# DLRM embedding lookup, pairwise feature interaction and top MLP

A Trainium2 kernel in raw Bass, and a series of changes to it. Each change is traced through the code, then its result is given.

For 512 items, the kernel fetches some embedding tables by one-hot matmuls, with vector and scalar building the one-hot planes and each table split into a high and a low half, and the other tables by indirect DMAs from gpsimd. Gathered rows are transposed on tensor into `turn_ps` and copied into `features`, where picked tables and the bottom output are also placed. For each tile of 128 items, tensor forms Gram matrices in `prod_ps`, vector transposes them into `grams`, scalar cuts bands from them, and `pairs_turn` transposes the bands into `turn_ps`, from which vector copies them into the `pairs` operand. A three-layer MLP then runs in the two PSUM banks of `mlp_ps`, with scalar evacuating each layer. Every order between engines is a hand-written semaphore count, and `w1_sb` is allocated after `onehot_far` has been released, so it reuses that space.

## The inputs

The reference program's inputs, by name, type and shape:

~~~text
r_bottom_output: float32 [512, 128]
ids: int32 [512, 26]
tbl_0: float32 [125000, 128]
tbl_1: float32 [1000, 128]
tbl_2: float32 [1000, 128]
tbl_3: float32 [12500, 128]
tbl_4: float32 [1000, 128]
tbl_5: float32 [1000, 128]
tbl_6: float32 [12500, 128]
tbl_7: float32 [1250, 128]
tbl_8: float32 [12500, 128]
tbl_9: float32 [12500, 128]
tbl_10: float32 [12500, 128]
tbl_11: float32 [1000, 128]
tbl_12: float32 [1250, 128]
tbl_13: float32 [1000, 128]
tbl_14: float32 [1000, 128]
tbl_15: float32 [12500, 128]
tbl_16: float32 [1000, 128]
tbl_17: float32 [12500, 128]
tbl_18: float32 [1250, 128]
tbl_19: float32 [12500, 128]
tbl_20: float32 [12500, 128]
tbl_21: float32 [1250, 128]
tbl_22: float32 [1000, 128]
tbl_23: float32 [1000, 128]
tbl_24: float32 [1000, 128]
tbl_25: float32 [1000, 128]
W_top1: float32 [479, 512]
b_top1: float32 [512]
W_top2: float32 [512, 256]
b_top2: float32 [256]
W_top3: float32 [256, 1]
~~~

## The kernel

This version passes the check below.

~~~python
import concourse.bass as bass
from concourse import mybir
from contextlib import ExitStack
BATCH, DIM, TABLES = 512, 128, 26
FEATURES = TABLES + 1
SLOTS = 32
TILE = 128
TILES = BATCH // TILE
HID1, HID2 = 512, 256
TURN = 4
STRIPS = 4
STRIP_ITEMS = TILE // STRIPS
BANDS = (FEATURES - 1) // 2
FIRSTS_PER_CHUNK = 9
CHUNKS = FEATURES // FIRSTS_PER_CHUNK
CHUNK_ROWS = FIRSTS_PER_CHUNK * BANDS
BIAS_ROW = CHUNK_ROWS
SMALL = [1, 2, 4, 5, 11, 13, 14, 16, 22, 23, 24, 25]
BIG = [7, 12, 18, 21]
BIG_COUPLES = [2, 4]
PICKED = SMALL[:4] + BIG[:2] + SMALL[4:6] + BIG[2:] + SMALL[6:]
PICKS = len(PICKED)
COUPLES = PICKS // 2
GATHERED = [f for f in range(TABLES) if f not in PICKED]
ORDER = PICKED + GATHERED
SMALL_ROWS, BIG_ROWS = 1000, 1250
RPP, BIG_RPP = -(-SMALL_ROWS // 128), -(-BIG_ROWS // 128)
RAWS = 3
WARM_UP = 14
HALF = RPP // 2
FIRST_G = 1 + PICKS
TURNS = [list(range(i, min(i + TURN, FEATURES))) for i in range(FIRST_G, FEATURES, TURN)]
NT = len(TURNS)
def rpp(i):
    return BIG_RPP if i // 2 in BIG_COUPLES else RPP
def places(i):
    half = rpp(i) // 2
    return list(range(half, rpp(i))) + list(range(1, half)) + [0]
def dve_onehots(j):
    return sum((2 if k == 0 else 1) * (rpp(2 * k) - 1) for k in range(j))
def act_onehots(j):
    return sum(2 if k == 0 else 1 for k in range(j))
AFTER_PICK = {2: [(0, 0)], 3: [(0, 1)], 4: [(0, 2)], 5: [(1, 0)], 6: [(1, 1)], 7: [(1, 2)], 9: [(2, 0)], 10: [(2, 1)],
              11: [(2, 2)], 12: [(3, 0)], 13: [(3, 1)], 14: [(3, 2)]}
TAIL_TURNS = [("z", 0), ("z", 1), ("z", 2), ("z", 3)]
TURN_ORDER = [rows for i in range(PICKS) for rows in AFTER_PICK.get(i, [])] + TAIL_TURNS
PLACE = {what: n for n, what in enumerate(TURN_ORDER)}
BY_ACT = [n < len(TURN_ORDER) - len(TAIL_TURNS) for n in range(len(TURN_ORDER))]
COPIES = [BY_ACT[:n + 1].count(BY_ACT[n]) for n in range(len(TURN_ORDER))]
def dlrm_tower(nc, bottom_turned, ids, picked_ids, picked, tables, w1, w2, b2, w3, out):
    f32, f32r, i32 = mybir.dt.float32, mybir.dt.float32r, mybir.dt.int32
    ALU, ACT = mybir.AluOpType, mybir.ActivationFunctionType
    with ExitStack() as ctx:
        def sb(name, shape, dt=f32):
            return ctx.enter_context(nc.sbuf_tensor(name, shape, dt))
        def ps(name, shape):
            return ctx.enter_context(nc.psum_tensor(name, shape, f32))
        def sem(name):
            return ctx.enter_context(nc.semaphore(name))
        ids_all = sb("ids_all", [128, TILES, TABLES], i32)
        ids_wide = [sb(f"ids_wide{i}", [128, 2, BATCH], i32) for i in range(2)]
        row_int = sb("row_int", [128, RPP + BIG_RPP], i32)
        row_of = sb("row_of", [128, RPP + BIG_RPP])
        minus_row = sb("minus_row", [128, RPP + BIG_RPP])
        distance = sb("distance", [128, 2, BATCH])
        table_raw = [sb(f"table_raw{i}", [128, BIG_RPP, DIM]) for i in range(RAWS)]
        table_hi = [sb(f"table_hi{i}", [128, BIG_RPP, DIM], f32r) for i in range(2)]
        table_lo = [sb(f"table_lo{i}", [128, BIG_RPP, DIM], f32r) for i in range(2)]
        onehot = [sb(f"onehot{i}", [128, RPP, 2, BATCH], f32r) for i in range(2)]
        bottom_t = sb("bottom_t", [128, BATCH])
        rows = [sb(f"rows{i}", [128, FEATURES - FIRST_G, DIM]) for i in range(2)]
        features = sb("features", [128, BATCH // 2, FEATURES, 2])
        grams = sb("grams", [128, FEATURES - 1 + BANDS, SLOTS])
        bands = [sb(f"bands{i}", [128, CHUNKS, CHUNK_ROWS]) for i in range(2)]
        pairs = [sb(f"pairs{i}", [128, CHUNKS, TILE]) for i in range(2)]
        ident = sb("ident", [128, 128])
        with nc.sbuf_tensor("onehot_far", [128, BIG_RPP - RPP, 2, BATCH], f32r) as onehot_far:
            pass
        w1_sb = sb("w1_sb", [128, CHUNKS + 1, HID1])
        w2_sb = sb("w2_sb", [128, HID1 // 128, HID2])
        b2_sb = sb("b2_sb", [128, HID2 // 128])
        w3_sb = sb("w3_sb", [128, HID2 // 128])
        h1 = sb("h1", [128, HID1 // 128, TILE])
        h2 = sb("h2", [128, HID2 // 128, TILE])
        y_sb = distance[0:1, 0, :]
        turn_ps = [ps(f"turn_ps{i}", [128, TURN, TILE]) for i in range(2)]
        prod_ps = [ps(f"prod_ps{i}", [128, STRIP_ITEMS, SLOTS]) for i in range(2)]
        mlp_ps = [ps(f"mlp_ps{i}", [128, 4, TILE]) for i in range(2)]
        pick_ps = mlp_ps
        def first_row(i):
            return RPP if rpp(i) > RPP else 0
        def onehot_of(i, c):
            if c < RPP:
                return onehot[i // 2 % 2][:, c, :, :]
            return onehot_far[:, c - RPP, :, :]
        ids_in = sem("ids_in")
        first_wide_in = sem("first_wide_in")
        wide_in = [sem(f"wide_in{i}") for i in range(2)]
        first_half_in = sem("first_half_in")
        first_hi_ready = sem("first_hi_ready")
        first_lo_ready = sem("first_lo_ready")
        table_in = [sem(f"table_in{i}") for i in range(RAWS)]
        bottom_in = sem("bottom_in")
        w1_in = sem("w1_in")
        mlp_in = sem("mlp_in")
        rows_in = [[sem(f"rows_in{i}_{g}") for g in range(NT)] for i in range(2)]
        ident_zero = sem("ident_zero")
        ident_ready = sem("ident_ready")
        row_int_ready = sem("row_int_ready")
        row_of_ready = sem("row_of_ready")
        minus_row_ready = sem("minus_row_ready")
        distance_ready = sem("distance_ready")
        onehot_act = sem("onehot_act")
        hi_ready = sem("hi_ready")
        lo_ready = sem("lo_ready")
        onehot_ready = sem("onehot_ready")
        picked_done = sem("picked_done")
        picks_ready = sem("picks_ready")
        fills_ready = sem("fills_ready")
        warm_ready = sem("warm_ready")
        bottom_ready = sem("bottom_ready")
        turned = sem("turned")
        turn_dve = sem("turn_dve")
        turn_act = sem("turn_act")
        prods_done = sem("prods_done")
        grams_ready = sem("grams_ready")
        bands_ready = sem("bands_ready")
        h1_done = sem("h1_done")
        h1_ready = sem("h1_ready")
        h2_done = sem("h2_done")
        h2_ready = sem("h2_ready")
        y_done = sem("y_done")
        y_ready = sem("y_ready")
        out_done = sem("out_done")
        block = ctx.enter_context(nc.Block())
        @block.sync
        def _(sp):
            sp.dma_start(ids_all[:], ids).then_inc(ids_in, 16)
            sp.dma_start(table_raw[0][:, HALF:RPP, :], picked[0][:, HALF:RPP, :]).then_inc(first_half_in, 16)
            sp.dma_start(table_raw[0][:, 0:HALF, :], picked[0][:, 0:HALF, :]).then_inc(table_in[0], 16)
            sp.dma_start(ids_wide[0][:, 1, :], picked_ids[0][1].partition_broadcast(128)).then_inc(wide_in[0], 16)
            for i in range(1, PICKS):
                if i % 2 == 1 and i + 1 < PICKS:
                    j = (i + 1) // 2
                    if j >= 2:
                        sp.wait_ge(onehot_ready, dve_onehots(j - 1))
                        sp.wait_ge(distance_ready, act_onehots(j - 1))
                    sp.dma_start(ids_wide[j % 2][:], picked_ids[j].partition_broadcast(128)).then_inc(wide_in[j % 2], 16)
                if i >= RAWS:
                    sp.wait_ge(lo_ready, i - RAWS + 1)
                    sp.wait_ge(hi_ready, i - RAWS + 1)
                sp.dma_start(table_raw[i % RAWS][:, 0:rpp(i), :], picked[i]).then_inc(table_in[i % RAWS], 16)
                if i == 2:
                    sp.dma_start(bottom_t[:], bottom_turned).then_inc(bottom_in, 16)
            sp.wait_ge(picked_done, 2 * BIG_COUPLES[-1] + 2)
            for c in range(CHUNKS + 1):
                sp.dma_start(w1_sb[:, c, :], w1[128 * c:128 * c + 128, :]).then_inc(w1_in, 16)
            sp.dma_start(w2_sb[:], w2.rearrange("(c p) n -> p c n", p=128)).then_inc(mlp_in, 16)
            sp.dma_start(b2_sb[:], b2).then_inc(mlp_in, 16)
            sp.dma_start(w3_sb[:], w3).then_inc(mlp_in, 16)
            sp.wait_ge(y_ready, TILES)
            sp.dma_start(out.rearrange("b n -> n b"), y_sb).then_inc(out_done, 16)
            sp.wait_ge(out_done, 16)
        @block.gpsimd
        def _(pool):
            nc.gpsimd.iota(row_int[:, 0:RPP], pattern=[[1, RPP]], base=0, channel_multiplier=RPP
                           ).then_inc(row_int_ready, 1)
            nc.gpsimd.iota(row_int[:, RPP:], pattern=[[1, BIG_RPP]], base=0, channel_multiplier=BIG_RPP
                           ).then_inc(row_int_ready, 1)
            nc.gpsimd.memset(ident[:], 0.0).then_inc(ident_zero, 1)
            pool.wait_ge(ident_zero, 1)
            nc.gpsimd.affine_select(out=ident[:], in_=ident[:], compare_op=ALU.not_equal, fill=1.0, base=0,
                                    pattern=[[-1, 128]], channel_multiplier=1).then_inc(ident_ready, 1)
            pool.wait_ge(ids_in, 16)
            for t in range(TILES):
                for g, turn in enumerate(TURNS):
                    if t >= 2:
                        pool.wait_ge(turned, PLACE[(t - 2, g)] + 1)
                    for slot in turn:
                        table = ORDER[slot - 1]
                        nc.gpsimd.indirect_dma_start(
                            out=rows[t % 2][:, slot - FIRST_G, :], out_offset=None, in_=tables[table],
                            in_offset=bass.IndirectOffsetOnAxis(ap=ids_all[:, t, table:table + 1], axis=0),
                        ).then_inc(rows_in[t % 2][g], 16)
        def copy_turned(engine_copy, n):
            what, part = TURN_ORDER[n]
            if what == "z":
                return engine_copy(pairs[part % 2][0:CHUNK_ROWS, :, :], turn_ps[n % 2][0:CHUNK_ROWS, 0:CHUNKS, :])
            slots = TURNS[part]
            dst = features[:, bass.ts(what, TILE // 2), slots[0]:slots[-1] + 1, :].rearrange("p b f i -> p f b i")
            return engine_copy(dst, turn_ps[n % 2][:, 0:len(slots), :].rearrange("p f (b i) -> p f b i", i=2))
        @block.vector
        def _(dve):
            def low_half(i, begin, end):
                return nc.vector.tensor_tensor(table_lo[i % 2][:, begin:end, :], table_raw[i % RAWS][:, begin:end, :],
                                               table_hi[i % 2][:, begin:end, :].bitcast(f32), ALU.subtract)
            def pick_operands(i):
                j = i // 2
                if i == 0:
                    dve.wait_ge(first_wide_in, 16)
                elif i == 1 or i % 2 == 0:
                    dve.wait_ge(wide_in[j % 2], 16 * (j // 2 + 1))
                if i % 2 == 0 and j >= 2:
                    dve.wait_ge(picked_done, 2 * (j - 1))
                for c in places(i)[:-1]:
                    row = row_of[:, first_row(i) + c:first_row(i) + c + 1]
                    if j == 0:
                        nc.vector.tensor_scalar(onehot[0][:, c, i, :], ids_wide[0][:, i, :], row,
                                                None, ALU.is_equal).then_inc(onehot_ready, 1)
                    elif i % 2 == 0:
                        nc.vector.tensor_scalar(onehot_of(i, c), ids_wide[j % 2][:], row,
                                                None, ALU.is_equal).then_inc(onehot_ready, 1)
                if i == 0:
                    dve.wait_ge(first_half_in, 16)
                    dve.wait_ge(first_hi_ready, 1)
                    low_half(0, HALF, RPP).then_inc(first_lo_ready, 1)
                dve.wait_ge(table_in[i % RAWS], 16 * (i // RAWS + 1))
                dve.wait_ge(hi_ready, i + 1)
                if i >= 2:
                    dve.wait_ge(picked_done, i - 1)
                low_half(i, 0, HALF if i == 0 else rpp(i)).then_inc(lo_ready, 1)
            def turn_out(n):
                dve.wait_ge(turned, n + 1)
                copy_turned(nc.vector.tensor_copy, n).then_inc(turn_dve, 1)
            def grams_out(t):
                dve.wait_ge(prods_done, t + 1)
                by_second = prod_ps[t % 2][:].rearrange("p m c -> p c m")
                if t >= 1:
                    dve.wait_ge(bands_ready, 2 * t)
                nc.vector.transpose(grams[:, 0:FEATURES - 1, :], by_second[:, 1:FEATURES, :]
                                    ).then_inc(grams_ready, 1)
                nc.vector.transpose(grams[:, FEATURES - 1:, :], by_second[:, 0:BANDS, :]
                                    ).then_inc(grams_ready, 1)
            nc.vector.memset(h1[:, 0, :], 0.0).then_inc(warm_ready, 1)
            dve.wait_ge(row_int_ready, 2)
            nc.vector.tensor_copy(row_of[:], row_int[:]).then_inc(row_of_ready, 1)
            for i in range(2):
                nc.vector.memset(pairs[i][96:128, :, :], 1.0).then_inc(fills_ready, 1)
                nc.vector.memset(prod_ps[i][:], 0.0).then_inc(fills_ready, 1)
            dve.wait_ge(row_of_ready, 1)
            for i in range(PICKS):
                pick_operands(i)
            dve.wait_ge(fills_ready, 4)
            grams_out(0)
            turn_out(PLACE[("z", 0)])
            grams_out(1)
            turn_out(PLACE[("z", 1)])
            grams_out(2)
            turn_out(PLACE[("z", 2)])
            grams_out(3)
            turn_out(PLACE[("z", 3)])
        @block.scalar
        def _(act):
            def table_high(i):
                j = i // 2
                minus = minus_row[:, first_row(i):first_row(i) + 1]
                if i == 0:
                    act.wait_ge(first_wide_in, 16)
                elif i == 1 or i % 2 == 0:
                    act.wait_ge(wide_in[j % 2], 16 * (j // 2 + 1))
                if i % 2 == 0 and j >= 1:
                    act.wait_ge(onehot_act, act_onehots(j))
                if j == 0:
                    nc.scalar.activation(distance[:, i, :], ids_wide[0][:, i, :], ACT.Abs, bias=minus
                                         ).then_inc(distance_ready, 1)
                elif i % 2 == 0:
                    nc.scalar.activation(distance[:], ids_wide[j % 2][:], ACT.Abs, bias=minus
                                         ).then_inc(distance_ready, 1)
                if i == 0:
                    act.wait_ge(first_half_in, 16)
                    nc.scalar.copy(table_hi[0][:, HALF:RPP, :], table_raw[0][:, HALF:RPP, :]
                                   ).then_inc(first_hi_ready, 1)
                act.wait_ge(table_in[i % RAWS], 16 * (i // RAWS + 1))
                if i >= 2:
                    act.wait_ge(picked_done, i - 1)
                end = HALF if i == 0 else rpp(i)
                nc.scalar.copy(table_hi[i % 2][:, 0:end, :], table_raw[i % RAWS][:, 0:end, :]).then_inc(hi_ready, 1)
                if j == 0:
                    act.wait_ge(distance_ready, i + 1)
                    nc.scalar.activation(onehot[0][:, 0, i, :], distance[:, i, :], ACT.Relu, bias=1.0, scale=-4.0
                                         ).then_inc(onehot_act, 1)
                elif i % 2 == 0:
                    act.wait_ge(distance_ready, act_onehots(j + 1))
                    if j >= 2:
                        act.wait_ge(picked_done, 2 * (j - 1))
                    nc.scalar.activation(onehot[j % 2][:, 0, :, :], distance[:], ACT.Relu, bias=1.0, scale=-4.0
                                         ).then_inc(onehot_act, 1)
            def pick_out(i):
                act.wait_ge(picked_done, i + 1)
                nc.scalar.copy(features[:, :, 1 + i, :],
                               pick_ps[i % 2][:].rearrange("p a (b i) -> p (a b) i", i=2)
                               ).then_inc(picks_ready, 1)
            def turn_out(n):
                act.wait_ge(turned, n + 1)
                copy_turned(nc.scalar.copy, n).then_inc(turn_act, 1)
            def bands_out(t):
                gram = grams[:]
                for half, (begin, end) in enumerate(((0, 1), (1, CHUNKS))):
                    act.wait_ge(grams_ready, 2 * t + half + 1)
                    band = bass.AP(gram.tensor, gram.offset + (SLOTS + 1) * FIRSTS_PER_CHUNK * begin,
                                   [gram.ap[0], [SLOTS + 1, FIRSTS_PER_CHUNK * (end - begin)], [SLOTS, BANDS]])
                    nc.scalar.copy(bands[t % 2][:, begin:end, :].rearrange("p q (f d) -> p (q f) d", d=BANDS), band
                                   ).then_inc(bands_ready, 1)
            def h1_out(t, bank):
                act.wait_ge(h1_done, 2 * t + bank + 1)
                nc.scalar.activation(h1[:, 2 * bank:2 * bank + 2, :], mlp_ps[bank][:, 0:2, :], ACT.Relu
                                     ).then_inc(h1_ready, 1)
            def h2_out(t, bank):
                act.wait_ge(h2_done, 2 * t + bank + 1)
                nc.scalar.activation(h2[:, bank, :], mlp_ps[bank][:, 2, :], ACT.Relu, bias=b2_sb[:, bank:bank + 1]
                                     ).then_inc(h2_ready, 1)
            def y_out(t):
                act.wait_ge(y_done, t + 1)
                nc.scalar.copy(y_sb[:, bass.ts(t, TILE)], mlp_ps[0][0:1, 3, :]).then_inc(y_ready, 1)
            act.dma_start(ids_wide[0][:, 0, :], picked_ids[0][0].partition_broadcast(128)).then_inc(first_wide_in, 16)
            act.wait_ge(row_int_ready, 2)
            nc.scalar.activation(minus_row[:], row_int[:], ACT.Copy, scale=-1.0).then_inc(minus_row_ready, 1)
            act.wait_ge(minus_row_ready, 1)
            for i in range(PICKS + 2):
                if i < PICKS:
                    table_high(i)
                if i == 3:
                    act.wait_ge(bottom_in, 16)
                    nc.scalar.copy(features[:, :, 0, :], bottom_t[:].rearrange("p (b i) -> p b i", i=2)).then_inc(bottom_ready, 1)
                for rows_of in AFTER_PICK.get(i - 2, []):
                    turn_out(PLACE[rows_of])
                if 1 <= i <= PICKS:
                    pick_out(i - 1)
            act.wait_ge(fills_ready, 4)
            act.wait_ge(mlp_in, 48)
            act.wait_ge(onehot_act, act_onehots(COUPLES))
            bands_out(0)
            bands_out(1)
            h1_out(0, 0)
            h1_out(0, 1)
            h2_out(0, 0)
            h2_out(0, 1)
            y_out(0)
            bands_out(2)
            h1_out(1, 0)
            h1_out(1, 1)
            h2_out(1, 0)
            h2_out(1, 1)
            y_out(1)
            bands_out(3)
            h1_out(2, 0)
            h1_out(2, 1)
            h2_out(2, 0)
            h2_out(2, 1)
            y_out(2)
            h1_out(3, 0)
            h1_out(3, 1)
            h2_out(3, 0)
            h2_out(3, 1)
            y_out(3)
        @block.tensor
        def _(pe):
            def pick(i):
                if i == 0:
                    pe.wait_ge(first_hi_ready, 1)
                else:
                    pe.wait_ge(hi_ready, i + 1)
                if i >= 2:
                    pe.wait_ge(picks_ready, i - 1)
                acc = pick_ps[i % 2][:].rearrange("p a b -> p (a b)")
                for n, c in enumerate(places(i)):
                    if i == 0 and n == HALF:
                        pe.wait_ge(hi_ready, 1)
                    before = dve_onehots(i // 2) + (RPP - 1 if i == 1 else 0)
                    if c == 0:
                        pe.wait_ge(onehot_act, i + 1 if i < 2 else act_onehots(i // 2 + 1))
                    elif i % 2 == 0 or i == 1:
                        pe.wait_ge(onehot_ready, before + n + 1)
                    nc.tensor.matmul(acc, table_hi[i % 2][:, c, :], onehot_of(i, c)[:, i % 2, :],
                                     start=(n == 0), stop=False)
                if i == 0:
                    pe.wait_ge(first_lo_ready, 1)
                else:
                    pe.wait_ge(lo_ready, i + 1)
                for n, c in enumerate(places(i)):
                    if i == 0 and n == HALF:
                        pe.wait_ge(lo_ready, 1)
                    last = nc.tensor.matmul(acc, table_lo[i % 2][:, c, :], onehot_of(i, c)[:, i % 2, :],
                                            start=False, stop=(n == rpp(i) - 1))
                last.then_inc(picked_done, 1)
            def copied(n):
                pe.wait_ge(turn_act if BY_ACT[n] else turn_dve, COPIES[n])
            def turn_bank_free(n):
                if n >= 2:
                    copied(n - 2)
            def turn(t, g):
                n = PLACE[(t, g)]
                pe.wait_ge(rows_in[t % 2][g], 16 * len(TURNS[g]) * (t // 2 + 1))
                turn_bank_free(n)
                for i, slot in enumerate(TURNS[g]):
                    last = nc.tensor.transpose(turn_ps[n % 2][:, i, :], rows[t % 2][:, slot - FIRST_G, :], ident[:])
                last.then_inc(turned, 1)
            def products(t, half):
                if half == 0:
                    for g in range(NT):
                        copied(PLACE[(t, g)])
                    if t >= 2:
                        pe.wait_ge(grams_ready, 2 * (t - 1))
                for m in range(STRIP_ITEMS // 2 * half, STRIP_ITEMS // 2 * (half + 1)):
                    for s in range(STRIPS):
                        b = TILE * t + STRIP_ITEMS * s + m
                        item = features[:, b // 2, :, b % 2]
                        last = nc.tensor.matmul(prod_ps[t % 2][32 * s:32 * s + FEATURES, m, 0:FEATURES],
                                                item, item, start=True, stop=True)
                if half == 1:
                    last.then_inc(prods_done, 1)
            def pairs_turn(t):
                n = PLACE[("z", t)]
                turn_bank_free(n)
                for q in range(CHUNKS):
                    if q < 2:
                        pe.wait_ge(bands_ready, 2 * t + q + 1)
                    last = nc.tensor.transpose(turn_ps[n % 2][0:CHUNK_ROWS, q, :], bands[t % 2][:, q, :], ident[:])
                last.then_inc(turned, 1)
            def layer1_units(t, n, c, start, stop):
                rhs = bottom_t[:, bass.ts(t, TILE)] if c == CHUNKS else pairs[t % 2][:, c, :]
                return nc.tensor.matmul(mlp_ps[n // 2][:, n % 2, :], w1_sb[:, c, 128 * n:128 * n + 128], rhs,
                                        start=start, stop=stop, skip_group_check=True)
            def layer1(t):
                for n in (2, 3, 0, 1):
                    if n == 0 and t >= 1:
                        pe.wait_ge(y_ready, t)
                    layer1_units(t, n, CHUNKS, n % 2 == 0, False)
                copied(PLACE[("z", t)])
                for n in range(4):
                    for c in range(CHUNKS):
                        last = layer1_units(t, n, c, False, c == CHUNKS - 1)
                    if n % 2 == 1:
                        last.then_inc(h1_done, 1)
            def layer2(t):
                for m in range(2):
                    for c in range(4):
                        if m == 0 and c % 2 == 0:
                            pe.wait_ge(h1_ready, 2 * t + c // 2 + 1)
                        last = nc.tensor.matmul(mlp_ps[m][:, 2, :], w2_sb[:, c, 128 * m:128 * m + 128], h1[:, c, :],
                                                start=(c == 0), stop=(c == 3))
                    last.then_inc(h2_done, 1)
            def layer3(t):
                for m in range(2):
                    pe.wait_ge(h2_ready, 2 * t + m + 1)
                    last = nc.tensor.matmul(mlp_ps[0][0:1, 3, :], w3_sb[:, m:m + 1], h2[:, m, :],
                                            start=(m == 0), stop=(m == 1))
                last.then_inc(y_done, 1)
            pe.wait_ge(warm_ready, 1)
            for _ in range(WARM_UP):
                nc.tensor.matmul(turn_ps[0][:, 0, :], h1[:, 0, :], h1[:, 0, :], start=True, stop=True)
            for i in range(PICKS):
                pick(i)
                for rows_of in AFTER_PICK.get(i, []):
                    if rows_of == (0, 0):
                        pe.wait_ge(ident_ready, 1)
                    turn(*rows_of)
            pe.wait_ge(fills_ready, 4)
            pe.wait_ge(bottom_ready, 1)
            pe.wait_ge(picks_ready, PICKS)
            products(0, 0)
            products(0, 1)
            products(1, 0)
            pairs_turn(0)
            products(1, 1)
            pe.wait_ge(w1_in, 16 * (CHUNKS + 1))
            pe.wait_ge(mlp_in, 48)
            layer1(0)
            products(2, 0)
            pairs_turn(1)
            layer2(0)
            layer3(0)
            products(2, 1)
            layer1(1)
            products(3, 0)
            pairs_turn(2)
            layer2(1)
            layer3(1)
            products(3, 1)
            layer1(2)
            pairs_turn(3)
            layer2(2)
            layer3(2)
            layer1(3)
            layer2(3)
            layer3(3)
_GATHERED = [f"tbl_{f}" for f in GATHERED]
def kernel(**inputs):
    import numpy as _np
    import concourse.bacc as _bacc
    from concourse import mybir as _mybir
    from concourse.bass_utils import run_bass_kernel_spmd as _run
    arrays = {n: _np.ascontiguousarray(inputs[n]) for n in ["W_top2"] + _GATHERED}
    arrays["bottom_turned"] = _np.ascontiguousarray(_np.asarray(inputs["r_bottom_output"]).T)
    for n in ("b_top2", "W_top3"):
        arrays[n] = _np.ascontiguousarray(_np.asarray(inputs[n]).reshape(HID2 // 128, 128).T)
    ids = _np.asarray(inputs["ids"])
    arrays["picked_ids"] = _np.ascontiguousarray(ids[:, PICKED].T).reshape(COUPLES, 2, BATCH)
    small = _np.zeros((len(SMALL), 128 * RPP, DIM), _np.float32)
    for i, f in enumerate(SMALL):
        small[i, :SMALL_ROWS] = _np.asarray(inputs[f"tbl_{f}"])
    arrays["picked_small"] = small.reshape(len(SMALL), 128, RPP, DIM)
    big = _np.zeros((len(BIG), 128 * BIG_RPP, DIM), _np.float32)
    for i, f in enumerate(BIG):
        big[i, :BIG_ROWS] = _np.asarray(inputs[f"tbl_{f}"])
    arrays["picked_big"] = big.reshape(len(BIG), 128, BIG_RPP, DIM)
    arrays["ids"] = _np.ascontiguousarray(ids.reshape(TILES, TILE, TABLES).transpose(1, 0, 2))
    w = _np.asarray(inputs["W_top1"])
    w1 = _np.zeros(((CHUNKS + 1) * 128, HID1), w.dtype)
    pair_row = _np.zeros((FEATURES, FEATURES), _np.int64)
    first, second = _np.triu_indices(FEATURES, k=1)
    pair_row[first, second] = pair_row[second, first] = _np.arange(len(first))
    feature = _np.array([0] + [1 + f for f in ORDER])
    one = _np.repeat(_np.arange(FEATURES), BANDS)
    other = (one + 1 + _np.tile(_np.arange(BANDS), FEATURES)) % FEATURES
    for q in range(CHUNKS):
        part = slice(CHUNK_ROWS * q, CHUNK_ROWS * (q + 1))
        w1[128 * q:128 * q + CHUNK_ROWS] = w[pair_row[feature[one[part]], feature[other[part]]]]
    w1[BIAS_ROW] = _np.asarray(inputs["b_top1"])
    w1[128 * CHUNKS:] = w[len(first):]
    arrays["W_top1"] = w1
    nc = _bacc.Bacc("TRN2", target_bir_lowering=False, num_devices=1)
    ap = {n: nc.dram_tensor(f"in_{n}_dram", a.shape, _mybir.dt.from_np(a.dtype), kind="ExternalInput").ap()
          for n, a in arrays.items()}
    out = nc.dram_tensor("out_0_dram", (BATCH, 1), _mybir.dt.float32, kind="ExternalOutput").ap()
    dlrm_tower(nc, ap["bottom_turned"], ap["ids"], ap["picked_ids"],
               [ap["picked_big"][BIG.index(f)] if f in BIG else ap["picked_small"][SMALL.index(f)] for f in PICKED],
               {f: ap[f"tbl_{f}"] for f in GATHERED}, ap["W_top1"], ap["W_top2"],
               ap["b_top2"], ap["W_top3"], out)
    r = _run(nc, [{f"in_{n}_dram": a for n, a in arrays.items()}], core_ids=[0])
    return r.results[0]["out_0_dram"]
~~~

## The check

Each version is built for the chip and then run in the instruction-level simulator with its race detector on. The run must end, and the outputs must be finite and agree with the reference within bounds. A version can fail by a data race (a PSUM bank conflict among them), a semaphore race, a deadlock, NaN or inf, wrong values, a read of memory that it has not written, or a refusal by the build. The simulator fills memory that was never written with NaN and refuses most reads of bytes that still belong to an earlier tile.

## Change 1, to the kernel above

~~~diff
--- before.py
+++ after.py
@@ -16,9 +16,9 @@
 CHUNK_ROWS = FIRSTS_PER_CHUNK * BANDS
 BIAS_ROW = CHUNK_ROWS
 SMALL = [1, 2, 4, 5, 11, 13, 14, 16, 22, 23, 24, 25]
-BIG = [7, 12, 18, 21]
-BIG_COUPLES = [2, 4]
-PICKED = SMALL[:4] + BIG[:2] + SMALL[4:6] + BIG[2:] + SMALL[6:]
+BIG = [7, 12]
+BIG_COUPLES = [2]
+PICKED = SMALL[:4] + BIG + SMALL[4:]
 PICKS = len(PICKED)
 COUPLES = PICKS // 2
 GATHERED = [f for f in range(TABLES) if f not in PICKED]
@@ -40,9 +40,9 @@
     return sum((2 if k == 0 else 1) * (rpp(2 * k) - 1) for k in range(j))
 def act_onehots(j):
     return sum(2 if k == 0 else 1 for k in range(j))
-AFTER_PICK = {2: [(0, 0)], 3: [(0, 1)], 4: [(0, 2)], 5: [(1, 0)], 6: [(1, 1)], 7: [(1, 2)], 9: [(2, 0)], 10: [(2, 1)],
-              11: [(2, 2)], 12: [(3, 0)], 13: [(3, 1)], 14: [(3, 2)]}
-TAIL_TURNS = [("z", 0), ("z", 1), ("z", 2), ("z", 3)]
+AFTER_PICK = {2: [(0, 0)], 3: [(0, 1)], 4: [(0, 2)], 6: [(1, 0)], 7: [(1, 1)], 8: [(1, 2)], 10: [(2, 0)], 11: [(2, 1)],
+              13: [(2, 2)]}
+TAIL_TURNS = [(3, 0), ("z", 0), (3, 1), ("z", 1), (3, 2), ("z", 2), ("z", 3)]
 TURN_ORDER = [rows for i in range(PICKS) for rows in AFTER_PICK.get(i, [])] + TAIL_TURNS
 PLACE = {what: n for n, what in enumerate(TURN_ORDER)}
 BY_ACT = [n < len(TURN_ORDER) - len(TAIL_TURNS) for n in range(len(TURN_ORDER))]
@@ -242,10 +242,13 @@
                 pick_operands(i)
             dve.wait_ge(fills_ready, 4)
             grams_out(0)
+            turn_out(PLACE[(3, 0)])
             turn_out(PLACE[("z", 0)])
             grams_out(1)
+            turn_out(PLACE[(3, 1)])
             turn_out(PLACE[("z", 1)])
             grams_out(2)
+            turn_out(PLACE[(3, 2)])
             turn_out(PLACE[("z", 2)])
             grams_out(3)
             turn_out(PLACE[("z", 3)])
@@ -460,9 +463,11 @@
             pe.wait_ge(picks_ready, PICKS)
             products(0, 0)
             products(0, 1)
+            turn(3, 0)
             products(1, 0)
             pairs_turn(0)
             products(1, 1)
+            turn(3, 1)
             pe.wait_ge(w1_in, 16 * (CHUNKS + 1))
             pe.wait_ge(mlp_in, 48)
             layer1(0)
@@ -471,6 +476,7 @@
             layer2(0)
             layer3(0)
             products(2, 1)
+            turn(3, 2)
             layer1(1)
             products(3, 0)
             pairs_turn(2)
~~~

The change moves two of the larger tables from the one-hot path to the gathers and interleaves the turns of the last tile with the tail. Two things are to be checked: whether vector and tensor issue the `TAIL_TURNS` in the order that `PLACE` and `COPIES` count, and whether `picked_done` at `2 * BIG_COUPLES[-1] + 2` covers every read of `onehot_far` before `w1_sb` is loaded.

`TURN_ORDER` has nine entries from `AFTER_PICK` at places 0 to 8, then `(3, 0)` at 9, `("z", 0)` at 10, `(3, 1)` at 11, `("z", 1)` at 12, `(3, 2)` at 13, and `("z", 2)` and `("z", 3)` at 14 and 15. Tensor calls `turn` and `pairs_turn` in that sequence, and vector's seven `turn_out` calls follow it, so `turned` is n + 1 at place n and `turn_dve` runs 1 to 7 as `COPIES` counts. Places 9 and 10 reuse the banks of 7 and 8 after `turn_act` 8 and 9. `products(3, 0)` needs `turn_dve` 5; that copy follows `grams_out(2)`, fed by the earlier-issued `products(2, 1)`. No circle forms.

`rpp` is 10 only for couple 2, picks 4 and 5, so only they read planes 8 and 9 in `onehot_far`. `pick(4)` waits for those planes at `onehot_ready` 25 and 26. The SP wait is 2 * 2 + 2 = 6. Each pick's last matmul adds one and matmuls complete in program order, so six covers picks 0 to 5. Picks 6 to 13 have 8 planes, all in `onehot`. `w1_sb` lands on finished data.

Verdict: it passes the check.

Result: the version passed the check.

## Change 2, on top of change 1

~~~diff
--- before.py
+++ after.py
@@ -82,7 +82,7 @@
         w3_sb = sb("w3_sb", [128, HID2 // 128])
         h1 = sb("h1", [128, HID1 // 128, TILE])
         h2 = sb("h2", [128, HID2 // 128, TILE])
-        y_sb = distance[0:1, 0, :]
+        y_sb = sb("y_sb", [128, TILES])
         turn_ps = [ps(f"turn_ps{i}", [128, TURN, TILE]) for i in range(2)]
         prod_ps = [ps(f"prod_ps{i}", [128, STRIP_ITEMS, SLOTS]) for i in range(2)]
         mlp_ps = [ps(f"mlp_ps{i}", [128, 4, TILE]) for i in range(2)]
@@ -158,9 +158,10 @@
             sp.dma_start(w2_sb[:], w2.rearrange("(c p) n -> p c n", p=128)).then_inc(mlp_in, 16)
             sp.dma_start(b2_sb[:], b2).then_inc(mlp_in, 16)
             sp.dma_start(w3_sb[:], w3).then_inc(mlp_in, 16)
-            sp.wait_ge(y_ready, TILES)
-            sp.dma_start(out.rearrange("b n -> n b"), y_sb).then_inc(out_done, 16)
-            sp.wait_ge(out_done, 16)
+            for t in range(TILES):
+                sp.wait_ge(y_ready, t + 1)
+                sp.dma_start(out[bass.ts(t, TILE), :], y_sb[:, t:t + 1]).then_inc(out_done, 16)
+            sp.wait_ge(out_done, 16 * TILES)
         @block.gpsimd
         def _(pool):
             nc.gpsimd.iota(row_int[:, 0:RPP], pattern=[[1, RPP]], base=0, channel_multiplier=RPP
@@ -305,16 +306,16 @@
                     nc.scalar.copy(bands[t % 2][:, begin:end, :].rearrange("p q (f d) -> p (q f) d", d=BANDS), band
                                    ).then_inc(bands_ready, 1)
             def h1_out(t, bank):
-                act.wait_ge(h1_done, 2 * t + bank + 1)
+                act.wait_ge(h1_done, 2 * t + (1 - bank) + 1)
                 nc.scalar.activation(h1[:, 2 * bank:2 * bank + 2, :], mlp_ps[bank][:, 0:2, :], ACT.Relu
                                      ).then_inc(h1_ready, 1)
             def h2_out(t, bank):
-                act.wait_ge(h2_done, 2 * t + bank + 1)
+                act.wait_ge(h2_done, 2 * t + (1 - bank) + 1)
                 nc.scalar.activation(h2[:, bank, :], mlp_ps[bank][:, 2, :], ACT.Relu, bias=b2_sb[:, bank:bank + 1]
                                      ).then_inc(h2_ready, 1)
             def y_out(t):
                 act.wait_ge(y_done, t + 1)
-                nc.scalar.copy(y_sb[:, bass.ts(t, TILE)], mlp_ps[0][0:1, 3, :]).then_inc(y_ready, 1)
+                nc.scalar.copy(y_sb[:, t:t + 1], mlp_ps[0][:, 3, 0:1]).then_inc(y_ready, 1)
             act.dma_start(ids_wide[0][:, 0, :], picked_ids[0][0].partition_broadcast(128)).then_inc(first_wide_in, 16)
             act.wait_ge(row_int_ready, 2)
             nc.scalar.activation(minus_row[:], row_int[:], ACT.Copy, scale=-1.0).then_inc(minus_row_ready, 1)
@@ -334,27 +335,27 @@
             act.wait_ge(onehot_act, act_onehots(COUPLES))
             bands_out(0)
             bands_out(1)
+            h1_out(0, 1)
             h1_out(0, 0)
-            h1_out(0, 1)
+            h2_out(0, 1)
             h2_out(0, 0)
-            h2_out(0, 1)
             y_out(0)
             bands_out(2)
+            h1_out(1, 1)
             h1_out(1, 0)
-            h1_out(1, 1)
+            h2_out(1, 1)
             h2_out(1, 0)
-            h2_out(1, 1)
             y_out(1)
             bands_out(3)
+            h1_out(2, 1)
             h1_out(2, 0)
-            h1_out(2, 1)
+            h2_out(2, 1)
             h2_out(2, 0)
-            h2_out(2, 1)
             y_out(2)
+            h1_out(3, 1)
             h1_out(3, 0)
-            h1_out(3, 1)
+            h2_out(3, 1)
             h2_out(3, 0)
-            h2_out(3, 1)
             y_out(3)
         @block.tensor
         def _(pe):
@@ -425,28 +426,33 @@
                 return nc.tensor.matmul(mlp_ps[n // 2][:, n % 2, :], w1_sb[:, c, 128 * n:128 * n + 128], rhs,
                                         start=start, stop=stop, skip_group_check=True)
             def layer1(t):
-                for n in (2, 3, 0, 1):
-                    if n == 0 and t >= 1:
+                for bank in (1, 0):
+                    if t >= 1 and bank == 1:
+                        pe.wait_ge(h2_ready, 2 * t - 1)
+                    elif t >= 1:
                         pe.wait_ge(y_ready, t)
-                    layer1_units(t, n, CHUNKS, n % 2 == 0, False)
-                copied(PLACE[("z", t)])
-                for n in range(4):
-                    for c in range(CHUNKS):
-                        last = layer1_units(t, n, c, False, c == CHUNKS - 1)
-                    if n % 2 == 1:
-                        last.then_inc(h1_done, 1)
+                    for n in (2 * bank, 2 * bank + 1):
+                        layer1_units(t, n, CHUNKS, n % 2 == 0, False)
+                    if bank == 1 and t >= 1:
+                        layer3(t - 1)
+                    if bank == 1:
+                        copied(PLACE[("z", t)])
+                    for n in (2 * bank, 2 * bank + 1):
+                        for c in range(CHUNKS):
+                            last = layer1_units(t, n, c, False, c == CHUNKS - 1)
+                    last.then_inc(h1_done, 1)
             def layer2(t):
-                for m in range(2):
-                    for c in range(4):
-                        if m == 0 and c % 2 == 0:
-                            pe.wait_ge(h1_ready, 2 * t + c // 2 + 1)
+                for m in (1, 0):
+                    for n, c in enumerate((2, 3, 0, 1)):
+                        if m == 1 and n % 2 == 0:
+                            pe.wait_ge(h1_ready, 2 * t + n // 2 + 1)
                         last = nc.tensor.matmul(mlp_ps[m][:, 2, :], w2_sb[:, c, 128 * m:128 * m + 128], h1[:, c, :],
-                                                start=(c == 0), stop=(c == 3))
+                                                start=(n == 0), stop=(n == 3))
                     last.then_inc(h2_done, 1)
             def layer3(t):
+                pe.wait_ge(h2_ready, 2 * t + 2)
                 for m in range(2):
-                    pe.wait_ge(h2_ready, 2 * t + m + 1)
-                    last = nc.tensor.matmul(mlp_ps[0][0:1, 3, :], w3_sb[:, m:m + 1], h2[:, m, :],
+                    last = nc.tensor.matmul(mlp_ps[0][:, 3, 0:1], h2[:, m, :], w3_sb[:, m:m + 1],
                                             start=(m == 0), stop=(m == 1))
                 last.then_inc(y_done, 1)
             pe.wait_ge(warm_ready, 1)
@@ -474,19 +480,16 @@
             products(2, 0)
             pairs_turn(1)
             layer2(0)
-            layer3(0)
             products(2, 1)
             turn(3, 2)
             layer1(1)
             products(3, 0)
             pairs_turn(2)
             layer2(1)
-            layer3(1)
             products(3, 1)
             layer1(2)
             pairs_turn(3)
             layer2(2)
-            layer3(2)
             layer1(3)
             layer2(3)
             layer3(3)
~~~

The change runs the MLP's bank 1 first, moves `layer3(t - 1)` into `layer1(t)`, and stores the output by tile from a transposed `y_sb`. Two things are to be checked: whether waits on `h2_ready` and `y_ready` keep each `mlp_ps` bank free of reads and open groups when `layer1` and `layer3` write it, and whether `h1_done`, `h1_ready` and `h2_done` counts match the new order.

In `layer1(t)` with t >= 1, bank 1 waits for `h2_ready` 2t - 1. Scalar runs `h2_out(t - 1, 1)` first, so that count means its read of `mlp_ps[1]` is over. `layer3(t - 1)` waits for 2t, by which `h2_out(t - 1, 0)` has read `mlp_ps[0]`. Bank 0's units wait for `y_ready` t, after `y_out` has read that bank. The Trainium skill's PSUM page says a first matmul clears the whole bank's bits on the 32-partition quadrants it writes. When `layer3` starts its group, bank 0 has none open: `layer2(t - 1)` is finished and bank 0's units come later. The groups open then, of units 2 and 3, are in bank 1, which is untouched.

`layer1` gives `h1_done` 2t + 1 for bank 1 and 2t + 2 for bank 0, and `2 * t + (1 - bank) + 1` asks exactly those. `h1_ready` 2t + 1 covers chunks 2 and 3, and 2t + 2 covers 0 and 1, matching `(2, 3, 0, 1)`. `layer2` runs m = 1 then m = 0, matching `h2_done` 2t + 1 and 2t + 2. `pairs_turn(2)` needs `bands_out(2)`, behind `y_out(0)`, and `layer3(0)` is issued earlier inside `layer1(1)`.

Verdict: it passes the check.

Result: the version passed the check.

## Change 3, on top of change 2

~~~diff
--- before.py
+++ after.py
@@ -310,7 +310,7 @@
                 nc.scalar.activation(h1[:, 2 * bank:2 * bank + 2, :], mlp_ps[bank][:, 0:2, :], ACT.Relu
                                      ).then_inc(h1_ready, 1)
             def h2_out(t, bank):
-                act.wait_ge(h2_done, 2 * t + (1 - bank) + 1)
+                act.wait_ge(h2_done, 2 * t + bank + 1)
                 nc.scalar.activation(h2[:, bank, :], mlp_ps[bank][:, 2, :], ACT.Relu, bias=b2_sb[:, bank:bank + 1]
                                      ).then_inc(h2_ready, 1)
             def y_out(t):
~~~

The change makes `h2_out` wait for `2 * t + bank + 1` on `h2_done`, in place of `2 * t + (1 - bank) + 1`. Two things are to be checked: whether each `h2_out` reads `mlp_ps[bank][:, 2, :]` only after `layer2` has finished that bank, and whether `layer2(t)` can make both `h2_done` increments without an `h2_ready` increment that `h2_out(t, 1)` has yet to give.

`layer2(t)` finishes m = 1 first, raising `h2_done` to 2t + 1, then m = 0, raising it to 2t + 2. Scalar calls `h2_out(t, 1)` before `h2_out(t, 0)`. The new wait for bank 1 is 2t + 2, so both banks are complete when it reads `mlp_ps[1][:, 2, :]`. Bank 0 now asks only 2t + 1, but its wait and activation stand behind the 2t + 2 wait in the same stream, which the Trainium skill's PSUM page describes as a strict FIFO for ScalarE. Bank 0 is therefore also read after its own group has ended.

Inside `layer2(t)` the waits are `h1_ready` 2t + 1 and 2t + 2, raised by `h1_out(t, 1)` and `h1_out(t, 0)`, both ahead of `h2_out(t, 1)` on scalar. The `h2_ready` waits met earlier in `layer1(t)`, 2t - 1 and, in `layer3(t - 1)`, 2t, belong to tile t - 1. Both `h2_done` increments thus arrive without tile t's `h2_ready`. `h2_out(t, 1)` still gives 2t + 1, so the bank 1 wait in `layer1(t + 1)` still means that `mlp_ps[1]` has been read.

Verdict: it passes the check.

Result: the version passed the check.
